# First raw-Bass version of a two-layer graph block: eight-head masked attention with residual and layernorm, then a two-branch neighbour aggregation with sigmoid gates, residual and layernorm

A Trainium2 kernel in raw Bass, reviewed for correctness before it was run.

## The reference

~~~python
import numpy as np
import jax
import jax.numpy as jnp
def _softmax(x, axis=-1):
    return jax.nn.softmax(x, axis=axis)
def _gelu(x):
    return jax.nn.gelu(x, approximate=True)
def _silu(x):
    return jax.nn.silu(x)
def _sigmoid(x):
    return jax.nn.sigmoid(x)
def _layernorm(x, axis=-1, eps=1e-05):
    m = jnp.mean(x, axis=axis, keepdims=True)
    v = jnp.var(x, axis=axis, keepdims=True)
    return (x - m) / jnp.sqrt(v + eps)
def _scatter_add(tgt, idx, src, axis=0):
    return tgt.at[idx].add(src)
def _segment_sum(src, seg, n):
    return jax.ops.segment_sum(src, seg, n)
kernel_name = 'mk_adj_resnorm_d2_adj_r2_4d058d'
def setup_inputs(seed: int=0):
    np.random.seed(seed)
    _w = jnp.asarray
    def _rec_inputs():
        import jax
        import jax.numpy as jnp
        _gk = jax.random.key(seed)
        x = -0.0005207 + 1.001 * jax.random.normal(jax.random.fold_in(_gk, 1), (3327, 256), jnp.float32)
        _a = jax.random.bernoulli(jax.random.fold_in(_gk, 2), 0.00120228, (3327, 3327))
        _af = _a.astype(jnp.float32)
        adj = _af
        return (x, adj)
    x, adj = _rec_inputs()
    def _L0_gnn_setup():
        import jax, jax.numpy as jnp
        import numpy as np
        N = 2048
        INPUT_DIM = 256
        KEY_DIM = 64
        OUT_DIM = 256
        N_HEADS = 8
        IDENTITY_BIAS = 0.01
        MASK_VAL = 1e+16
        def _xavier(key, shape, gain=np.sqrt(2.0)):
            std = gain * np.sqrt(2.0 / (shape[-2] + shape[-1]))
            return jax.random.normal(key, shape, dtype=jnp.float32) * np.float32(std)
        key = jax.random.key(seed)
        kx, ka, kk, kq, kv, ko = jax.random.split(key, 6)
        node_matrix = jax.random.normal(kx, (N, INPUT_DIM), dtype=jnp.float32)
        adjacency_matrix = jax.random.bernoulli(ka, 0.01, (N, N)).astype(jnp.float32)
        Wks = _xavier(kk, (N_HEADS, INPUT_DIM, KEY_DIM))
        Wqs = _xavier(kq, (N_HEADS, INPUT_DIM, KEY_DIM))
        Wvs = _xavier(kv, (N_HEADS, INPUT_DIM, KEY_DIM))
        Wo = _xavier(ko, (N_HEADS, KEY_DIM, OUT_DIM))
        return {'node_matrix': node_matrix, 'adjacency_matrix': adjacency_matrix, 'Wks': Wks, 'Wqs': Wqs, 'Wvs': Wvs, 'Wo': Wo}
    _L0_gnn_all = _L0_gnn_setup()
    _L0_gnn_in = {k: v for k, v in _L0_gnn_all.items() if k in ('Wks', 'Wqs', 'Wvs', 'Wo')}
    del _L0_gnn_all
    def _L1_gnn_setup():
        import jax, jax.numpy as jnp
        import numpy as np
        N = 3072
        D_IN = 256
        D_OUT = 256
        DENSITY = 0.005
        key = jax.random.key(seed)
        ks = jax.random.split(key, 12)
        x = jax.random.normal(ks[0], (N, D_IN), dtype=jnp.float32)
        adj_a = (jax.random.uniform(ks[1], (N, N)) < DENSITY).astype(jnp.float32)
        adj_b = (jax.random.uniform(ks[2], (N, N)) < DENSITY).astype(jnp.float32)
        W_sa = jax.random.normal(ks[3], (D_IN, D_OUT), dtype=jnp.float32) * (1.414 / np.sqrt(D_IN + D_OUT))
        a_sa = jax.random.normal(ks[4], (1, 2 * D_OUT), dtype=jnp.float32) * (1.414 / np.sqrt(1 + 2 * D_OUT))
        stdv = 1.0 / np.sqrt(D_OUT)
        W_gcnb = jax.random.uniform(ks[5], (D_IN, D_OUT), minval=-stdv, maxval=stdv, dtype=jnp.float32)
        b_gcnb = jax.random.uniform(ks[6], (D_OUT,), minval=-stdv, maxval=stdv, dtype=jnp.float32)
        s = 1.0 / np.sqrt(2 * D_IN)
        Wa = jax.random.uniform(ks[7], (1, 2 * D_IN), minval=-s, maxval=s, dtype=jnp.float32)
        ba = jax.random.uniform(ks[8], (1,), minval=-s, maxval=s, dtype=jnp.float32)
        Wb = jax.random.uniform(ks[9], (1, 2 * D_IN), minval=-s, maxval=s, dtype=jnp.float32)
        bb = jax.random.uniform(ks[10], (1,), minval=-s, maxval=s, dtype=jnp.float32)
        return {'x': x, 'adj_a': adj_a, 'adj_b': adj_b, 'W_sa': W_sa, 'a_sa': a_sa, 'W_gcnb': W_gcnb, 'b_gcnb': b_gcnb, 'Wa': Wa, 'ba': ba, 'Wb': Wb, 'bb': bb}
    _L1_gnn_all = _L1_gnn_setup()
    _L1_gnn_in = {k: v for k, v in _L1_gnn_all.items() if k in ('W_sa', 'a_sa', 'W_gcnb', 'b_gcnb', 'Wa', 'ba', 'Wb', 'bb')}
    del _L1_gnn_all
    return {'x': x, 'adj': adj, 'L0_gnn_Wks': _L0_gnn_in['Wks'], 'L0_gnn_Wqs': _L0_gnn_in['Wqs'], 'L0_gnn_Wvs': _L0_gnn_in['Wvs'], 'L0_gnn_Wo': _L0_gnn_in['Wo'], 'L1_gnn_W_sa': _L1_gnn_in['W_sa'], 'L1_gnn_a_sa': _L1_gnn_in['a_sa'], 'L1_gnn_W_gcnb': _L1_gnn_in['W_gcnb'], 'L1_gnn_b_gcnb': _L1_gnn_in['b_gcnb'], 'L1_gnn_Wa': _L1_gnn_in['Wa'], 'L1_gnn_ba': _L1_gnn_in['ba'], 'L1_gnn_Wb': _L1_gnn_in['Wb'], 'L1_gnn_bb': _L1_gnn_in['bb']}
def reference(x, adj, L0_gnn_Wks, L0_gnn_Wqs, L0_gnn_Wvs, L0_gnn_Wo, L1_gnn_W_sa, L1_gnn_a_sa, L1_gnn_W_gcnb, L1_gnn_b_gcnb, L1_gnn_Wa, L1_gnn_ba, L1_gnn_Wb, L1_gnn_bb):
    import jax
    import jax.numpy as jnp
    def _L0_gnn_ref(node_matrix, adjacency_matrix, Wks, Wqs, Wvs, Wo):
        import jax, jax.numpy as jnp
        import numpy as np
        N = 2048
        INPUT_DIM = 256
        KEY_DIM = 64
        OUT_DIM = 256
        N_HEADS = 8
        IDENTITY_BIAS = 0.01
        MASK_VAL = 1e+16
        def _xavier(key, shape, gain=np.sqrt(2.0)):
            std = gain * np.sqrt(2.0 / (shape[-2] + shape[-1]))
            return jax.random.normal(key, shape, dtype=jnp.float32) * np.float32(std)
        n = node_matrix.shape[0]
        kd = Wks.shape[-1]
        eye = jnp.eye(n, dtype=node_matrix.dtype)
        adj = jnp.maximum(adjacency_matrix, eye)
        q = jnp.einsum('nd,hdk->hnk', node_matrix, Wqs)
        k = jnp.einsum('nd,hdk->hnk', node_matrix, Wks)
        v = jnp.einsum('nd,hdk->hnk', node_matrix, Wvs)
        scores = jnp.einsum('hqk,hmk->hqm', q, k) * kd ** (-0.5)
        scores = scores + IDENTITY_BIAS * eye - MASK_VAL * (1.0 - adj)
        att = jax.nn.softmax(scores, axis=-1)
        return jnp.einsum('hqm,hmk,hko->qo', att, v, Wo)
    def _L1_gnn_ref(x, adj_a, adj_b, W_sa, a_sa, W_gcnb, b_gcnb, Wa, ba, Wb, bb):
        import jax, jax.numpy as jnp
        import numpy as np
        N = 3072
        D_IN = 256
        D_OUT = 256
        DENSITY = 0.005
        type_sum_a = adj_a @ x
        type_sum_b = adj_b @ x
        attn_a = jax.nn.sigmoid(jnp.concatenate([type_sum_a, x], axis=1) @ Wa.T + ba)
        attn_b = jax.nn.sigmoid(jnp.concatenate([type_sum_b, x], axis=1) @ Wb.T + bb)
        h = x @ W_sa
        Hd = h.shape[1]
        s_left = h @ a_sa[0, :Hd]
        s_right = h @ a_sa[0, Hd:]
        scores = s_left[:, None] + s_right[None, :]
        e = jnp.where(adj_a != 0, jnp.exp(-jax.nn.leaky_relu(scores, 0.01)), 0.0)
        attn = e / (jnp.sum(e, axis=1, keepdims=True) + 1e-05)
        x_a = attn @ h
        x_b = adj_b @ (x @ W_gcnb) + b_gcnb
        return jax.nn.sigmoid(attn_a * x_a + attn_b * x_b)
    x = _layernorm(x + _L0_gnn_ref(x, adj, L0_gnn_Wks, L0_gnn_Wqs, L0_gnn_Wvs, L0_gnn_Wo), axis=-1)
    x = _layernorm(x + _L1_gnn_ref(x, adj, adj, L1_gnn_W_sa, L1_gnn_a_sa, L1_gnn_W_gcnb, L1_gnn_b_gcnb, L1_gnn_Wa, L1_gnn_ba, L1_gnn_Wb, L1_gnn_bb), axis=-1)
    return x
_drawn_inputs = setup_inputs
def setup_inputs(seed=0):
    import zlib
    import numpy as np
    out = dict(_drawn_inputs(seed))
    spreads = {}
    factors = {'L1_gnn_b_gcnb': 8.0}
    for name, (base, spread) in spreads.items():
        noise = np.random.default_rng([zlib.crc32(name.encode()), seed]).standard_normal(out[name].shape)
        drawn = base * np.exp(spread * noise) if base else spread * noise
        out[name] = jnp.asarray(drawn.astype(out[name].dtype))
    for name, factor in factors.items():
        out[name] = (out[name] * factor).astype(out[name].dtype)
    return out
~~~

## The kernel

A first version; none has passed the check yet.

The kernel keeps the node features, Q/K/V for one pair of heads and both adjacency row buffers in SBUF, and runs the masked softmax attention per 128-row tile, adding each head's projected output into the resident `xs`. It then normalises in place, rebuilds the transposed features, folds the attention vectors into per-node scalars, and aggregates raw adjacency rows and exponentiated scores against `xs` before applying the weights. All fp32 work is spread over the engines with hand-counted semaphores; TensorE transposes are drained alternately by ScalarE and VectorE. The output is written in one store after the second layernorm.

~~~python
from contextlib import ExitStack
import concourse.bass as bass
from concourse import mybir
F32 = mybir.dt.float32
ALU = mybir.AluOpType
ACT = mybir.ActivationFunctionType
AX_X = mybir.AxisListType.X
P = 128
BIG = 1e16
def adj_resnorm(nc, x, xT, adj, Wq, Wk, Wv, Wo, W_sa, W_saT, a_sa, W_gcn, b_gcn, Wab, bab, out):
    NP, D = x.shape
    NT = NP // P
    HK = Wq.shape[1]
    KD = 64
    NHP = HK // P
    DC = D // P
    NCH = 8
    CW = NP // NCH
    GROUPS = [4, 3, 3, 3, 4, 3, 3, 3]
    START = [sum(GROUPS[:g]) for g in range(8)]
    assert sum(GROUPS) == NT and NT % 2 == 0 and CW <= 512
    PROJ = 3 * NCH
    PER_HP = PROJ + NT * 2 * NCH
    EPS = 1e-5
    NORM0 = 3 * NT + 1
    HEAD1 = NORM0 + 5
    STEPS = 12
    LAST = HEAD1 + NT * STEPS + NORM0
    with ExitStack() as ctx:
        def sb(name, shape):
            return ctx.enter_context(nc.sbuf_tensor(name, shape, F32))
        def pb(name, shape):
            return ctx.enter_context(nc.psum_tensor(name, shape, F32))
        def sem(name):
            return ctx.enter_context(nc.semaphore(name))
        ident = sb("ident", [P, P])
        eye_bias = sb("eye_bias", [P, P])
        xs = sb("xs", [P, NT, D])
        big = sb("big", [P, 2 * NP])
        xTs = big[:, :].rearrange("p (c n) -> p c n", c=DC)
        wpair = sb("wpair", [P, 3, DC, P])
        wo_s = sb("wo_s", [P, D])
        QK = sb("QK", [P, 2 * NP])
        QT, KT = QK[:, 0:NP], QK[:, NP:2 * NP]
        V = sb("V", [P, NT, P])
        SR = V[:].rearrange("p t m -> p (t m)")
        qtile = sb("qtile", [P, P])
        bias = [sb(f"bias{u}", [P, NP]) for u in range(2)]
        prob = [sb(f"prob{h}", [P, NP]) for h in range(2)]
        PT = [sb(f"PT{h}", [P, NP]) for h in range(2)]
        negmax = sb("negmax", [P, 2])
        rowmax = sb("rowmax", [P, 2])
        rowsum = sb("rowsum", [P, 2])
        rinv = sb("rinv", [P, 2])
        oT = sb("oT", [P, P])
        stats = sb("stats", [P, NT, 6])
        mv = sb("mv", [P, NT, 2])
        std = sb("std", [P, NT])
        rstd = sb("rstd", [P, NT])
        wsa = sb("wsa", [P, DC, D])
        wsaT = sb("wsaT", [P, DC, D])
        asa = sb("asa", [P, DC, 2])
        wgcn = sb("wgcn", [P, DC, D])
        wab = sb("wab", [P, 2 * DC, 2])
        bab_b = sb("bab_b", [P, 2])
        bg_b = sb("bg_b", [P, D])
        coef = sb("coef", [P, DC, 4])
        ones = sb("ones", [P, P])
        wr_b = sb("wr_b", [P, DC, P])
        node = sb("node", [P, NT, 4])
        zs = sb("zs", [P, 2, D])
        zT = sb("zT", [P, 4, P])
        gate = sb("gate", [P, 2])
        esum = sb("esum", [P, 1])
        yt = sb("yt", [P, D])
        ys = QK[:, :].rearrange("p (t d) -> p t d", d=D)
        S = [pb(f"S{b}", [P, 512]) for b in range(4)]
        T = [pb(f"T{b}", [P, 512]) for b in range(2)]
        O = pb("O", [P, 512])
        R = pb("R", [P, 512])
        s_id = sem("s_id")
        s_x = sem("s_x")
        s_w = sem("s_w")
        s_adj = [sem(f"s_adj{u}") for u in range(2)]
        s_bias = [sem(f"s_bias{u}") for u in range(2)]
        s_bias_used = [sem(f"s_bias_used{u}") for u in range(2)]
        s_chunk = sem("s_chunk")
        s_taken = sem("s_taken")
        s_q = sem("s_q")
        s_max = sem("s_max")
        s_dve = sem("s_dve")
        s_exp = sem("s_exp")
        s_tr = [sem(f"s_tr{b}") for b in range(2)]
        s_cp = [sem(f"s_cp{b}") for b in range(2)]
        s_pv = sem("s_pv")
        s_oT = sem("s_oT")
        s_res = sem("s_res")
        s_acc = sem("s_acc")
        s_att = sem("s_att")
        s_v = sem("s_v")
        s_w1 = sem("s_w1")
        s_var = sem("s_var")
        s_std = sem("s_std")
        s_coef = sem("s_coef")
        s_xT = sem("s_xT")
        s_xTc = sem("s_xTc")
        s_sr = sem("s_sr")
        s_node = sem("s_node")
        s_adj1 = [sem(f"s_adj1{u}") for u in range(2)]
        s_leak = sem("s_leak")
        s_ee = sem("s_ee")
        s_z = sem("s_z")
        s_zs = sem("s_zs")
        s_zT = sem("s_zT")
        s_zTc = sem("s_zTc")
        s_f = sem("s_f")
        s_gz = sem("s_gz")
        s_ge = sem("s_ge")
        s_y = sem("s_y")
        s_ye = sem("s_ye")
        s_out = sem("s_out")
        with nc.Block() as block:
            @block.sync
            def _(sp):
                sp.dma_start(xs[:], x.rearrange("(t p) d -> p t d", p=P)).then_inc(s_x, 16)
                sp.dma_start(xTs, xT.rearrange("(c p) n -> p c n", p=P)).then_inc(s_x, 16)
                with sp.Fori(0, NHP) as hp:
                    sp.wait_ge(s_acc, hp * (2 * NT))
                    for w, W in enumerate((Wq, Wk, Wv)):
                        sp.dma_start(wpair[:, w], W.rearrange("(c p) (h m) -> h p c m", p=P, m=P)[bass.ds(hp, 1)].rearrange("h p c m -> (h p) c m")).then_inc(s_w, 16)
                    sp.dma_start(wo_s[:], Wo.rearrange("(h p) d -> h p d", p=P)[bass.ds(hp, 1)].rearrange("h p d -> (h p) d")).then_inc(s_w, 16)
                    with sp.Fori(0, NT // 2) as t2:
                        for u in range(2):
                            sp.wait_ge(s_bias_used[u], hp * (NT // 2) + t2)
                            sp.dma_start(bias[u][:], adj[bass.ds((t2 * 2 + u) * P, P), :]).then_inc(s_adj[u], 16)
                for dst, src in ((wsa[:], W_sa.rearrange("(c p) n -> p c n", p=P)), (wsaT[:], W_saT.rearrange("(c p) n -> p c n", p=P)),
                                 (asa[:], a_sa.rearrange("(c p) n -> p c n", p=P)), (wgcn[:], W_gcn.rearrange("(c p) n -> p c n", p=P)),
                                 (wab[:], Wab.rearrange("(c p) n -> p c n", p=P)), (bab_b[:], bab.partition_broadcast(P)),
                                 (bg_b[:], b_gcn.partition_broadcast(P))):
                    sp.dma_start(dst, src).then_inc(s_w1, 16)
                sp.wait_ge(s_acc, NHP * NT * 2)
                with sp.Fori(0, NT // 2) as t2:
                    for u in range(2):
                        sp.wait_ge(s_z, t2 * 4)
                        sp.dma_start(bias[u][:], adj[bass.ds((t2 * 2 + u) * P, P), :]).then_inc(s_adj1[u], 16)
                sp.wait_ge(s_var, 2)
                sp.wait_ge(s_v, LAST)
                sp.dma_start(out.rearrange("(t p) d -> p t d", p=P), ys[:]).then_inc(s_out, 16)
                sp.wait_ge(s_out, 16)
            @block.gpsimd
            def _(pool):
                pool.memset(ident[:], 0.0).then_inc(s_id, 1)
                pool.memset(eye_bias[:], -BIG).then_inc(s_id, 1)
                pool.wait_ge(s_id, 2)
                for m, one in ((ident, 1.0), (eye_bias, 0.01)):
                    pool.affine_select(out=m[:], in_=m[:], compare_op=ALU.not_equal, fill=one, base=0,
                                       pattern=[[-1, P]], channel_multiplier=1).then_inc(s_id, 1)
            @block.tensor
            def _(pe):
                pe.wait_ge(s_id, 4)
                pe.wait_ge(s_x, 32)
                with pe.Fori(0, NHP) as hp:
                    pe.wait_ge(s_w, hp * 64 + 64)
                    n = 0
                    for w in range(2):
                        for c in range(NCH):
                            pe.wait_ge(s_taken, hp * PER_HP + n + 1)
                            for dc in range(DC):
                                mm = nc.tensor.matmul(S[n % 4][:, 0:CW], wpair[:, w, dc, :], xTs[:, dc, c * CW:(c + 1) * CW],
                                                      start=dc == 0, stop=dc == DC - 1)
                            mm.then_inc(s_chunk, 1)
                            n += 1
                    for g in range(8):
                        pe.wait_ge(s_taken, hp * PER_HP + n + 1)
                        for b in range(GROUPS[g]):
                            k = START[g] + b
                            for dc in range(DC):
                                mm = nc.tensor.matmul(S[n % 4][:, b * P:(b + 1) * P], xTs[:, dc, k * P:(k + 1) * P],
                                                      wpair[:, 2, dc, :], start=dc == 0, stop=dc == DC - 1)
                        mm.then_inc(s_chunk, 1)
                        n += 1
                    with pe.Fori(0, NT) as i:
                        it = hp * NT + i
                        pe.wait_ge(s_q, it + 1)
                        for h in range(2):
                            for c in range(NCH):
                                m = h * NCH + c
                                pe.wait_ge(s_taken, hp * PER_HP + i * (2 * NCH) + PROJ + m + 1)
                                nc.tensor.matmul(S[m % 4][:, 0:CW], qtile[h * KD:(h + 1) * KD, :],
                                                 KT[h * KD:(h + 1) * KD, c * CW:(c + 1) * CW],
                                                 start=True, stop=True).then_inc(s_chunk, 1)
                        for h in range(2):
                            pe.wait_ge(s_exp, it * 2 + h + 1)
                            def pv(g):
                                pe.wait_ge(s_cp[g % 2], it * 8 + h * 4 + g // 2 + 1)
                                for b in range(GROUPS[g]):
                                    k = START[g] + b
                                    mm = nc.tensor.matmul(O[h * KD:(h + 1) * KD, 0:P], V[:, k, h * KD:(h + 1) * KD],
                                                          PT[h][:, k * P:(k + 1) * P], start=k == 0, stop=k == NT - 1)
                                return mm
                            for g in range(8):
                                pe.wait_ge(s_cp[g % 2], it * 8 + h * 4 + g // 2)
                                for b in range(GROUPS[g]):
                                    k = START[g] + b
                                    mm = nc.tensor.transpose(T[g % 2][:, b * P:(b + 1) * P], prob[h][:, k * P:(k + 1) * P], ident[:])
                                mm.then_inc(s_tr[g % 2], 1)
                                if g:
                                    pv(g - 1)
                            pv(7).then_inc(s_pv, 1)
                            pe.wait_ge(s_oT, it * 2 + h + 1)
                            pe.wait_ge(s_acc, it * 2 + h)
                            nc.tensor.matmul(R[:, 0:D], oT[h * KD:(h + 1) * KD, :], wo_s[h * KD:(h + 1) * KD, :],
                                             start=True, stop=True).then_inc(s_res, 1)
                pe.wait_ge(s_w1, 16 * 7)
                pe.wait_ge(s_acc, NHP * NT * 2)
                for dc in range(DC):
                    for oc in range(DC):
                        mm = nc.tensor.matmul(R[:, dc * 2:dc * 2 + 2], wsaT[:, oc, dc * P:(dc + 1) * P], asa[:, oc, :],
                                              start=oc == 0, stop=oc == DC - 1)
                mm.then_inc(s_coef, 1)
                pe.wait_ge(s_v, NORM0)
                for t in range(NT):
                    if t:
                        pe.wait_ge(s_xTc, t)
                    for dc in range(DC):
                        mm = nc.tensor.transpose(S[0][:, dc * P:(dc + 1) * P], xs[:, t, dc * P:(dc + 1) * P], ident[:])
                    mm.then_inc(s_xT, 1)
                pe.wait_ge(s_xTc, NT)
                pe.wait_ge(s_coef, 3)
                for c in range(NCH):
                    if c:
                        pe.wait_ge(s_xTc, NT + c)
                    for dc in range(DC):
                        mm = nc.tensor.matmul(S[1][:, 0:CW], wr_b[:, dc, :], xTs[:, dc, c * CW:(c + 1) * CW],
                                              start=dc == 0, stop=dc == DC - 1)
                    mm.then_inc(s_sr, 1)
                for t in range(NT):
                    for dc in range(DC):
                        mm = nc.tensor.matmul(S[2][:, t * 4:t * 4 + 4], xTs[:, dc, t * P:(t + 1) * P], coef[:, dc, :],
                                              start=dc == 0, stop=dc == DC - 1)
                mm.then_inc(s_node, 1)
                pe.wait_ge(s_node, 2)
                with pe.Fori(0, NT // 2) as t2:
                    for u in range(2):
                        i = t2 * 2 + u
                        it = NHP * NT + t2 * 2 + u
                        for h in range(2):
                            if h == 0:
                                pe.wait_ge(s_adj1[u], t2 * 16 + 16)
                                src = bias[u]
                            else:
                                pe.wait_ge(s_ee, i * 2 + 2)
                                src = prob[0]
                            def agg(g):
                                pe.wait_ge(s_cp[g % 2], it * 8 + h * 4 + g // 2 + 1)
                                for b in range(GROUPS[g]):
                                    k = START[g] + b
                                    mm = nc.tensor.matmul(S[h][:, 0:D], PT[h][:, k * P:(k + 1) * P], xs[:, k, :],
                                                          start=k == 0, stop=k == NT - 1)
                                return mm
                            for g in range(8):
                                pe.wait_ge(s_cp[g % 2], it * 8 + h * 4 + g // 2)
                                for b in range(GROUPS[g]):
                                    k = START[g] + b
                                    mm = nc.tensor.transpose(T[g % 2][:, b * P:(b + 1) * P], src[:, k * P:(k + 1) * P], ident[:])
                                mm.then_inc(s_tr[g % 2], 1)
                                if g:
                                    agg(g - 1)
                            agg(7).then_inc(s_z, 1)
                        pe.wait_ge(s_zs, i + 1)
                        for q in range(4):
                            mm = nc.tensor.transpose(S[2][:, q * P:(q + 1) * P], zs[:, q // 2, (q % 2) * P:(q % 2 + 1) * P], ident[:])
                        mm.then_inc(s_zT, 1)
                        pe.wait_ge(s_zTc, i + 1)
                        pe.wait_ge(s_y, i)
                        for dc in range(DC):
                            nc.tensor.matmul(R[:, 0:D], zT[:, 2 + dc, :], wsa[:, dc, :], start=dc == 0, stop=dc == DC - 1)
                        for dc in range(DC):
                            nc.tensor.matmul(R[:, D:2 * D], zT[:, dc, :], wgcn[:, dc, :], start=dc == 0, stop=dc == DC - 1)
                        for dc in range(DC):
                            mm = nc.tensor.matmul(O[:, 0:2], zT[:, dc, :], wab[:, dc, :], start=dc == 0, stop=dc == DC - 1)
                        mm.then_inc(s_f, 1)
            @block.scalar
            def _(act):
                with act.Fori(0, NHP) as hp:
                    act.wait_ge(s_taken, hp * PER_HP + PROJ + 4)
                    with act.Fori(0, NT) as i:
                        it = hp * NT + i
                        act.wait_ge(s_chunk, hp * PER_HP + i * (2 * NCH) + PROJ)
                        nc.scalar.activation(qtile[:], QT[:, bass.ds(i * P, P)], ACT.Copy, scale=KD ** -0.5).then_inc(s_q, 1)
                        for h in range(2):
                            act.wait_ge(s_max, it * 2 + h + 1)
                            nc.scalar.activation(prob[h][:], prob[h][:], ACT.Exp, bias=negmax[:, h:h + 1],
                                                 accum_out=rowsum[:, h:h + 1]).then_inc(s_exp, 1)
                        for h in range(2):
                            for g in range(0, 8, 2):
                                act.wait_ge(s_tr[0], it * 8 + h * 4 + g // 2 + 1)
                                w = GROUPS[g] * P
                                nc.scalar.activation(PT[h][:, START[g] * P:START[g] * P + w], T[0][:, 0:w], ACT.Copy).then_inc(s_cp[0], 1)
                            act.wait_ge(s_pv, it * 2 + h + 1)
                            nc.scalar.activation(oT[h * KD:(h + 1) * KD, :], O[h * KD:(h + 1) * KD, 0:P], ACT.Copy).then_inc(s_oT, 1)
                act.wait_ge(s_var, 1)
                nc.scalar.activation(std[:], std[:], ACT.Sqrt).then_inc(s_std, 1)
                with act.Fori(0, NT // 2) as t2:
                    for u in range(2):
                        i = t2 * 2 + u
                        it = NHP * NT + t2 * 2 + u
                        for h in range(2):
                            if h == 1:
                                act.wait_ge(s_leak, i + 1)
                                nc.scalar.activation(prob[1][:], prob[1][:], ACT.Exp, scale=-1.0).then_inc(s_ee, 1)
                            for g in range(0, 8, 2):
                                act.wait_ge(s_tr[0], it * 8 + h * 4 + g // 2 + 1)
                                w = GROUPS[g] * P
                                nc.scalar.activation(PT[h][:, START[g] * P:START[g] * P + w], T[0][:, 0:w], ACT.Copy).then_inc(s_cp[0], 1)
                        act.wait_ge(s_zT, i + 1)
                        nc.scalar.activation(zT[:].rearrange("p a b -> p (a b)"), S[2][:], ACT.Copy).then_inc(s_zTc, 1)
                        act.wait_ge(s_gz, i + 1)
                        nc.scalar.activation(gate[:], gate[:], ACT.Exp, scale=-1.0).then_inc(s_ge, 1)
                        act.wait_ge(s_y, i + 1)
                        nc.scalar.activation(yt[:], yt[:], ACT.Exp, scale=-1.0).then_inc(s_ye, 1)
                act.wait_ge(s_var, 2)
                nc.scalar.activation(std[:], std[:], ACT.Sqrt).then_inc(s_std, 1)
            @block.vector
            def _(dve):
                for b in range(4):
                    nc.vector.memset(S[b][:], 0.0).then_inc(s_taken, 1)
                dve.wait_ge(s_x, 32)
                dve.wait_ge(s_id, 4)
                with dve.Fori(0, NHP) as hp:
                    n = 0
                    for buf in (QT, KT):
                        for c in range(NCH):
                            dve.wait_ge(s_chunk, hp * PER_HP + n + 1)
                            nc.vector.tensor_copy(buf[:, c * CW:(c + 1) * CW], S[n % 4][:, 0:CW]).then_inc(s_taken, 1)
                            n += 1
                    for g in range(8):
                        dve.wait_ge(s_chunk, hp * PER_HP + n + 1)
                        w = GROUPS[g] * P
                        nc.vector.tensor_copy(V[:, START[g]:START[g] + GROUPS[g], :].rearrange("p a b -> p (a b)"),
                                              S[n % 4][:, 0:w]).then_inc(s_taken, 1)
                        n += 1
                    with dve.Fori(0, NT // 2) as t2:
                        for u in range(2):
                            it = hp * NT + t2 * 2 + u
                            base = hp * PER_HP + t2 * (4 * NCH) + u * 2 * NCH + PROJ
                            it2 = hp * (NT // 2) + t2
                            dve.wait_ge(s_adj[u], it2 * 16 + 16)
                            nc.vector.tensor_scalar(bias[u][:], bias[u][:], BIG, -BIG, ALU.mult, ALU.add).then_inc(s_bias[u], 1)
                            dve.wait_ge(s_bias[u], it2 * 2 + 1)
                            diag = bias[u][:, bass.ds((t2 * 2 + u) * P, P)]
                            nc.vector.tensor_tensor(diag, diag, eye_bias[:], ALU.max).then_inc(s_bias[u], 1)
                            dve.wait_ge(s_bias[u], it2 * 2 + 2)
                            for h in range(2):
                                for c in range(NCH):
                                    m = h * NCH + c
                                    dve.wait_ge(s_chunk, base + m + 1)
                                    nc.vector.tensor_tensor(prob[h][:, c * CW:(c + 1) * CW], S[m % 4][:, 0:CW],
                                                            bias[u][:, c * CW:(c + 1) * CW], ALU.add).then_inc(s_taken, 1)
                                dve.wait_ge(s_taken, base + h * NCH + NCH + 4)
                                top = nc.vector.reduce_max(rowmax[:, h:h + 1], prob[h][:], AX_X)
                                if h == 0:
                                    top.then_inc(s_dve, 1)
                                    dve.wait_ge(s_dve, it + 1)
                                else:
                                    top.then_inc(s_bias_used[u], 1)
                                    dve.wait_ge(s_bias_used[u], hp * (NT // 2) + t2 + 1)
                                nc.vector.tensor_scalar(negmax[:, h:h + 1], rowmax[:, h:h + 1], -1.0, None,
                                                        ALU.mult).then_inc(s_max, 1)
                            for h in range(2):
                                for g in range(1, 8, 2):
                                    dve.wait_ge(s_tr[1], it * 8 + h * 4 + g // 2 + 1)
                                    w = GROUPS[g] * P
                                    nc.vector.tensor_copy(PT[h][:, START[g] * P:START[g] * P + w], T[1][:, 0:w]).then_inc(s_cp[1], 1)
                                dve.wait_ge(s_exp, it * 2 + h + 1)
                                nc.vector.reciprocal(rinv[:, h:h + 1], rowsum[:, h:h + 1]).then_inc(s_att, 1)
                                dve.wait_ge(s_att, it * 2 + h + 1)
                                dve.wait_ge(s_res, it * 2 + h + 1)
                                row = xs[:, bass.ds(t2 * 2 + u, 1), :].rearrange("p a d -> p (a d)")
                                nc.vector.scalar_tensor_tensor(out=row, in0=R[:, 0:D], scalar=rinv[:, h:h + 1], in1=row,
                                                               op0=ALU.mult, op1=ALU.add).then_inc(s_acc, 1)
                                dve.wait_ge(s_acc, it * 2 + h + 1)
                def layernorm(buf, n0, k):
                    with dve.Fori(0, NT) as t:
                        nc.vector.bn_stats(stats[:, bass.ds(t, 1), :].rearrange("p a d -> p (a d)"),
                                           buf[:, bass.ds(t, 1), :].rearrange("p a d -> p (a d)")).then_inc(s_v, 1)
                    dve.wait_ge(s_v, n0 + NT)
                    for t in range(NT):
                        nc.vector.bn_aggr(mv[:, t, :], stats[:, t, :]).then_inc(s_v, 1)
                    dve.wait_ge(s_v, n0 + 2 * NT)
                    nc.vector.tensor_scalar(std[:], mv[:, :, 1], EPS, None, ALU.add).then_inc(s_var, 1)
                    dve.wait_ge(s_std, k + 1)
                    nc.vector.reciprocal(rstd[:], std[:]).then_inc(s_v, 1)
                    dve.wait_ge(s_v, n0 + 2 * NT + 1)
                    with dve.Fori(0, NT) as t:
                        row = buf[:, bass.ds(t, 1), :].rearrange("p a d -> p (a d)")
                        nc.vector.tensor_scalar(row, row, mv[:, bass.ds(t, 1), 0], rstd[:, bass.ds(t, 1)], ALU.subtract,
                                                ALU.mult).then_inc(s_v, 1)
                layernorm(xs, 0, 0)
                dve.wait_ge(s_coef, 1)
                nc.vector.tensor_copy(coef[:, :, 0:2], R[:, 0:2 * DC].rearrange("p (c k) -> p c k", k=2)).then_inc(s_v, 1)
                nc.vector.tensor_copy(coef[:, :, 2:4], wab[:, DC:2 * DC, :]).then_inc(s_v, 1)
                nc.vector.memset(ones[:], 1.0).then_inc(s_v, 1)
                dve.wait_ge(s_v, NORM0 + 3)
                for dc in range(DC):
                    nc.vector.tensor_scalar(wr_b[:, dc, :], ones[:], coef[:, dc, 1:2], None, ALU.mult).then_inc(s_coef, 1)
                for t in range(NT):
                    dve.wait_ge(s_xT, t + 1)
                    nc.vector.tensor_copy(xTs[:, :, t * P:(t + 1) * P],
                                          S[0][:, 0:D].rearrange("p (c n) -> p c n", c=DC)).then_inc(s_xTc, 1)
                for c in range(NCH):
                    dve.wait_ge(s_sr, c + 1)
                    nc.vector.tensor_copy(SR[:, c * CW:(c + 1) * CW], S[1][:, 0:CW]).then_inc(s_xTc, 1)
                dve.wait_ge(s_node, 1)
                nc.vector.tensor_copy(node[:].rearrange("p t k -> p (t k)"), S[2][:, 0:NT * 4]).then_inc(s_node, 1)
                dve.wait_ge(s_node, 2)
                for k in range(2):
                    nc.vector.tensor_scalar(node[:, :, 2 + k], node[:, :, 2 + k], bab_b[:, k:k + 1], None, ALU.add).then_inc(s_v, 1)
                dve.wait_ge(s_v, HEAD1)
                dve.wait_ge(s_xTc, NT + NCH)
                with dve.Fori(0, NT // 2) as t2:
                    for u in range(2):
                        i = t2 * 2 + u
                        it = NHP * NT + t2 * 2 + u
                        n = 0
                        def step(ins):
                            nonlocal n
                            n += 1
                            ins.then_inc(s_v, 1)
                            dve.wait_ge(s_v, i * STEPS + (HEAD1 + n))
                        def copies(h):
                            for g in range(1, 8, 2):
                                dve.wait_ge(s_tr[1], it * 8 + h * 4 + g // 2 + 1)
                                w = GROUPS[g] * P
                                nc.vector.tensor_copy(PT[h][:, START[g] * P:START[g] * P + w], T[1][:, 0:w]).then_inc(s_cp[1], 1)
                        step(nc.vector.tensor_scalar(prob[1][:], SR[:], node[:, bass.ds(i, 1), 0], None, ALU.add))
                        step(nc.vector.scalar_tensor_tensor(out=prob[1][:], in0=prob[1][:], scalar=0.01, in1=prob[1][:],
                                                            op0=ALU.mult, op1=ALU.max))
                        dve.wait_ge(s_adj1[u], t2 * 16 + 16)
                        nc.vector.tensor_tensor(prob[1][:], prob[1][:], bias[u][:], ALU.mult).then_inc(s_leak, 1)
                        copies(0)
                        dve.wait_ge(s_ee, i * 2 + 1)
                        nc.vector.tensor_tensor_reduce(out=prob[0][:], in0=prob[1][:], in1=bias[u][:], scale=1.0, scalar=0.0,
                                                       op0=ALU.mult, op1=ALU.add, accum_out=esum[:]).then_inc(s_ee, 1)
                        copies(1)
                        dve.wait_ge(s_ee, i * 2 + 2)
                        step(nc.vector.tensor_scalar(esum[:], esum[:], 1e-5, None, ALU.add))
                        step(nc.vector.reciprocal(esum[:], esum[:]))
                        dve.wait_ge(s_z, i * 2 + 2)
                        step(nc.vector.tensor_copy(zs[:, 0, :], S[0][:, 0:D]))
                        nc.vector.tensor_scalar(zs[:, 1, :], S[1][:, 0:D], esum[:, 0:1], None, ALU.mult).then_inc(s_zs, 1)
                        dve.wait_ge(s_f, i + 1)
                        nc.vector.tensor_tensor(gate[:], O[:, 0:2], node[:, bass.ds(i, 1), 2:4].rearrange("p a k -> p (a k)"),
                                                ALU.add).then_inc(s_gz, 1)
                        step(nc.vector.tensor_tensor(yt[:], R[:, D:2 * D], bg_b[:], ALU.add))
                        dve.wait_ge(s_ge, i + 1)
                        step(nc.vector.tensor_scalar(gate[:], gate[:], 1.0, None, ALU.add))
                        step(nc.vector.reciprocal(gate[:], gate[:]))
                        step(nc.vector.tensor_scalar(yt[:], yt[:], gate[:, 1:2], None, ALU.mult))
                        nc.vector.scalar_tensor_tensor(out=yt[:], in0=R[:, 0:D], scalar=gate[:, 0:1], in1=yt[:],
                                                       op0=ALU.mult, op1=ALU.add).then_inc(s_y, 1)
                        dve.wait_ge(s_ye, i + 1)
                        step(nc.vector.tensor_scalar(yt[:], yt[:], 1.0, None, ALU.add))
                        step(nc.vector.reciprocal(yt[:], yt[:]))
                        step(nc.vector.tensor_tensor(ys[:, bass.ds(i, 1), :].rearrange("p a d -> p (a d)"), yt[:],
                                                     xs[:, bass.ds(i, 1), :].rearrange("p a d -> p (a d)"), ALU.add))
                        assert n == STEPS
                layernorm(ys, HEAD1 + NT * STEPS, 1)
def kernel(**inputs):
    import numpy as _np
    import concourse.bacc as _bacc
    from concourse import mybir as _mybir
    from concourse.bass_utils import run_bass_kernel_spmd as _run
    a = {k: _np.asarray(v) for k, v in inputs.items()}
    N, D = a["x"].shape
    NP = -(-N // 128) * 128
    x = _np.zeros((NP, D), a["x"].dtype)
    x[:N] = a["x"]
    adj = _np.zeros((NP, NP), a["adj"].dtype)
    adj[:N, :N] = a["adj"]
    def heads_last(w):
        return w.transpose(1, 0, 2).reshape(D, -1)
    laid = {
        "x": x, "xT": x.T, "adj": adj,
        "Wq": heads_last(a["L0_gnn_Wqs"]), "Wk": heads_last(a["L0_gnn_Wks"]), "Wv": heads_last(a["L0_gnn_Wvs"]),
        "Wo": a["L0_gnn_Wo"].reshape(-1, D),
        "W_sa": a["L1_gnn_W_sa"], "W_saT": a["L1_gnn_W_sa"].T, "a_sa": a["L1_gnn_a_sa"].reshape(2, D).T,
        "W_gcn": a["L1_gnn_W_gcnb"], "b_gcn": a["L1_gnn_b_gcnb"],
        "Wab": _np.concatenate([a["L1_gnn_Wa"], a["L1_gnn_Wb"]], 0).T,
        "bab": _np.concatenate([a["L1_gnn_ba"], a["L1_gnn_bb"]]),
    }
    nc = _bacc.Bacc("TRN2", target_bir_lowering=False, num_devices=1)
    arrays, args = {}, []
    for name, v in laid.items():
        v = _np.ascontiguousarray(v)
        arrays[f"in_{name}"] = v
        args.append(nc.dram_tensor(f"in_{name}", v.shape, _mybir.dt.from_np(v.dtype), kind="ExternalInput").ap())
    args.append(nc.dram_tensor("out_0", (NP, D), _mybir.dt.float32, kind="ExternalOutput").ap())
    adj_resnorm(nc, *args)
    r = _run(nc, [arrays], core_ids=[0])
    return r.results[0]["out_0"][:N]
~~~

## The check

The check is the build for the chip, then a run in the instruction-level simulator with its race detector on. The run must end, and the outputs must be finite and agree with the reference within bounds. The ways it can end:

A. it passes
B. a data race: two accesses to the same memory (SBUF, PSUM or DRAM) that nothing orders, a PSUM bank conflict among them
C. a semaphore race: a wait that different increments can meet, or an increment or clear that is not ordered with a wait and can change what the wait sees
D. deadlock or hang: instructions wait on each other for ever, whether the build finds the cycle, the simulator stops, or the run times out
E. NaN or inf turns up in an output or on the way
F. wrong values: finite, but they differ from the reference by more than the check allows
G. a read of memory that was never written or still holds another tile's data, or an access out of bounds
H. the build refuses the kernel: no space, an operand or instruction that the hardware rules do not allow, or a check of the builder such as low-precision accumulation
I. the chip stops the program with an error

## The review, before the run

Sizes: NP=3328, NT=26, NHP=4, CW=416, PROJ=24, PER_HP=440, NORM0=79, HEAD1=84, LAST=475.

**Space.** SBUF sums to about 190 KiB per partition, against roughly 208 KiB usable on the Trainium skill's SBUF page. PSUM is S×4, T×2, O, R: exactly eight banks.

**S ring.** Four memsets put `s_taken` at 4. Chunk n waits for n+1, which means chunk n-4 has drained. 24, 16 and 440 are all multiples of 4, so `n % 4` and `m % 4` agree across trips. The `reduce_max` wait `base + h * NCH + NCH + 4` counts every add into `prob[h]`.

**qtile, Q, K, V.** ScalarE waits for `s_taken` = 28 on the first pair, so all projections have landed. It rewrites `qtile` only after `s_chunk` covers the previous tile's 16 score matmuls. The next pair's weights wait for `s_acc` = 52·hp.

**bias[u].** The load waits for `s_bias_used[u]`, raised by the h=1 `reduce_max` after every add. In the second layer the reload waits for `s_z` = 4·t2. PE reaches that only after `s_ee` 2i+2, so the VectorE reads are covered too.

**T and PT.** Each (tile, h) raises `s_tr` and `s_cp` by 4 per parity, matching `it * 8 + h * 4 + g // 2`. The second layer continues at it=104. T[0] is drained only by ScalarE and T[1] only by VectorE.

**O and R.** PE waits for `s_oT` before moving on and for `s_acc` before rewriting R. The second layer uses `pe.wait_ge(s_y, i)`. Groups sharing a bank run one after another; by the skill's PSUM page a start clears bits, not data, so finished columns survive.

**Same-engine VectorE hazards.** `rowmax`, `rinv`, `coef`, `node`, `esum`, `gate` and `yt` each have a wait between producer and consumer; the skill's VectorE page says the drain alone does not protect these. The loop has twelve `step` calls. `s_v` runs 79, then 3+2 to 84, then 312 to 396, then 79 to 475.

**Shared counters.** `s_ee` is raised by ScalarE, then by VectorE after it has waited for 2i+1. `s_coef` and `s_node` go PE then VectorE in the same way. No wait can be met by the wrong increment. DMA waits use full totals: 32, 64 per pair, 112, and 16 per slot.

**Deadlock.** VectorE issues the leaky product before `copies(0)`. ScalarE drains h=0 before waiting for `s_leak`. PE finishes h=0 before waiting for `s_ee`. The order closes.

**Aliases.** `SR` over V, `ys` over QK and the rewritten `xTs` all begin after their old readers have finished.

**Numerics.** `adj*1e16-1e16` gives exactly 0 or -1e16. The diagonal max gives 0.01, so every row has a finite maximum. Padding node 3327 attends only to itself and stays zero. Second-layer masked scores become exp(0)·0. A row without neighbours gives 0·(1/1e-5)=0. `adj@(x@W)` is regrouped as `(adj@x)@W`, and the gcn bias is added before the gate, as in the reference. Head order and the `Wab` split match.

**Uninitialised reads.** Every drain reads only `GROUPS[g] * P` columns. `bg_b`, `bab_b` and `wab` reach VectorE through PE's `s_w1` wait and then `s_coef`.

**Least trust.** The builder's acceptance of a few forms is the weakest point. The merge `"h p c m -> (h p) c m"` joins a size-one dim whose stride does not match. Loop-indexed pointer scalars such as `mv[:, bass.ds(t, 1), 0]` are another. So are the many register-valued waits on PE, and fp32 matmuls with outputs at partition 64. Nothing shown forbids them, but no line of the kernel proves them legal either.

A 63%, B 6%, C 3%, D 4%, E 2%, F 6%, G 2%, H 13%, I 1%.

Forecast: A

## The result

The version passed the check.

## Why

No earlier version and no run with a part left out is shown. One pass is the evidence, and every slip below is "not run".

**S banks.** VectorE's memsets put `s_taken` at 4. PE waits for `hp * PER_HP + n + 1` before chunk n, so chunks up to n-4 have been drained and `S[n % 4]` is free. A pair uses 440 chunks, the projections 24 and a tile 16, all multiples of 4, so the bank index and the count keep step over all trips. Without the `+ 1`, PE could start writing a bank while VectorE still drained it.

**PT blocks.** Each half of a tile gives four copies on each of `s_cp[0]` and `s_cp[1]`. `pe.wait_ge(s_cp[g % 2], it * 8 + h * 4 + g // 2 + 1)` in `pv` and `agg` makes PE read a block only after its own copy. Layer two continues at `it = NHP * NT + t2 * 2 + u`, which starts at 104. Without the `+ 1`, the first group could be read before any copy had filled it.

**Adjacency buffers.** In layer one, `s_bias_used[u]` is raised by the h=1 `reduce_max`, issued after a wait that counts all 16 adds of the tile. In layer two, `sp.wait_ge(s_z, t2 * 4)` asks for both tiles of the previous trip. PE raises the second `s_z` of a tile only after waiting for `s_ee` at 2i+2, so VectorE has finished with the buffer too. With `t2 * 2`, the t2=1 load of `bias[1]` could start when only tile 0 had finished and tile 1 still needed it.

**One counter, two writers.** ScalarE takes `s_ee` to 2i+1. VectorE waits for that before its `tensor_tensor_reduce` takes it to 2i+2. Without `dve.wait_ge(s_ee, i * 2 + 1)`, the reduction would race with the in-place Exp.

**The long VectorE count.** The first layernorm brings `s_v` to 79 and five more increments bring it to `HEAD1` = 84. The aggregation loop makes twelve `step` calls for each of 26 tiles, two tiles a trip, giving 396, and the second layernorm ends at 475. `sp.wait_ge(s_v, LAST)` therefore holds the store until every row is scaled. If `HEAD1` were one lower, each `step` wait would be met by the increment before its own, and the store could start before the last row was written.

**R and O.** `pe.wait_ge(s_acc, it * 2 + h)` and `pe.wait_ge(s_y, i)` protect R. The same order also follows from other waits: PE needs VectorE's later `s_cp[1]` copies, or its later `s_zs`, before it reaches R again.

**Numbers.** `adj*1e16-1e16` is 0 or -1e16, and the diagonal is lifted to 0.01, so every softmax row has a finite maximum. Layer two multiplies by adjacency again after Exp, so masked entries contribute zero. The `1e-5` keeps the reciprocal finite for a row without neighbours.

**Not settled.** The pass shows that the build accepted the merges, loop-indexed scalars and register-valued waits. It does not give the distance to the tolerance, nor show which waits could be removed.

## On a chip

No chip run is shown, so timing on silicon and the size of the real error are open. In particular, nothing shown says how closely the simulator's `ACT.Exp` and `ACT.Sqrt` follow the chip's tables; this rests on the code's use of those functions and on nothing measured.

## The review in hindsight

The forecast was right. What decided it was carrying the counters across every trip: the S ring with 24, 16 and 440 as multiples of 4, `s_cp` continuing at it=104, and `s_v` going 79, 84, 396, 475. It also checked that each shared counter has a wait between its two writers.

The doubt about builder forms, 13% on H, was reasonable since no line of the kernel proves them legal; the pass has now settled that for this build.

One sentence is too broad: "Every drain reads only `GROUPS[g] * P` columns." The Q, K, score and SR drains read `CW` columns, and ScalarE reads the whole of `S[2][:]`. They are safe for other reasons: the matmuls write exactly `0:CW`, and four 128-column transposes fill all 512 columns of `S[2]`.

The review was right that `s_y` and `s_acc` protect R; VectorE's program order and later semaphores also give that order.

## What to carry to other kernels

In a kernel with hand-counted semaphores, write the starting value, the increments per trip and the total for each counter, and compare them with every wait up to the last. When a bank index is taken modulo the ring size, check that each loop's chunk count is a multiple of it. When two engines raise one semaphore, look for a wait that puts the second increment after the first. For a buffer refilled by DMA, find the waits on the issuing queue and check that together they cover every reader, not only the last one named.
